# A change to a kernel

A Trainium2 kernel in raw Bass. Each change is traced through the code before it is run; then its result is given, and at the end why.

## The inputs

From the reference program:

~~~python
kernel_name = 'mk_lm_tower_d1_tok_ids768_r4_3e7bb3'
~~~

The reference program's inputs, by name, type and shape:

~~~text
x: int32 [64, 128]
fside_BSS_adj_cooc: float32 [64, 128, 128]
itok_BS_1_30519: int32 [64, 128]
fside_BSS_adj_het: float32 [64, 128, 128]
itok_BS_0_30521: int32 [64, 128]
fside_BSS_adj_isg: float32 [64, 128, 128]
itok_BS_1_30520: int32 [64, 128]
L0_tok_word_emb: float32 [30522, 192]
L0_tok_pos_emb: float32 [128, 192]
L0_tok_W_cooc: float32 [16, 192]
L0_tok_b_cooc: float32 [16]
L0_tok_W_het: float32 [16, 192]
L0_tok_b_het: float32 [16]
L0_tok_W_isg: float32 [16, 192]
L0_tok_b_isg: float32 [16]
L0_tok_W_proj: float32 [192, 240]
L0_tok_b_proj: float32 [192]
L0_tok_ln_gamma: float32 [192]
L0_tok_ln_beta: float32 [192]
L0_attn_w1: float32 [16, 3]
L0_attn_b1: float32 [16]
L0_attn_w2: float32 [16, 16]
L0_attn_b2: float32 [16]
L0_attn_w3: float32 [192, 16]
L0_attn_b3: float32 [192]
L0_attn_freq: float32 [16]
L0_attn_deltas_abs: float32 [192]
L0_attn_bias: float32 [192]
L0_ffn_Wr: float32 [8, 192]
L0_ffn_Wi: float32 [8, 768, 192]
L0_ffn_bi: float32 [8, 768]
L0_ffn_Wo: float32 [8, 192, 768]
L0_ffn_bo: float32 [8, 192]
~~~

## The kernel

This version passes the check below. Parts that the changes do not touch are left out, as marked.

~~~python
from contextlib import ExitStack
import concourse.bass as bass
from concourse import mybir
B, S, D = 64, 128, 192
V = 30522
GRAPHS, GD = 3, 16
E, F = 8, 768
D0 = 128
D1 = D - D0
PG = D1 + GRAPHS * GD
Q = 4
NQ = B // Q
FC = F // 128
WI, WO = 2 * F, FC * D
WE = WI + WO
UP, DOWN = WI + FC, WO + D
BLOB = UP + DOWN
XROW = 2 * D + 4
TS = 256
NT = (2 * B * S + E * (TS - 1)) // TS
NC = NT * TS // 128
CC = 8
NCH = D // CC
RING = 4
KG = GRAPHS * Q
QG = 4
GRP = QG * Q
NG = NQ // QG
XR = D // D1
HC = D // 2
PIECES = ((0, 8), (8, 24), (32, 32))
GROUPS = ((0, 32), (32, 32))
HALF = B // 2
W3 = 3
WB = 2
ROUNDS = -(-NT // WB)
FIRST = 3
AHEAD = 5
RX = 6
RY = 4
TG = 16
TB = B // TG
PICKS = 2 * TB
ID_0 = float((127 + 7 - B) * S)
NFFT = 2 * S
EPS_TOK, EPS_LN = 1e-12, 1e-5
TWO_PI = 6.283185307179586
# ... lines 48 to 50 left out
MAGIC = 12582912.0
SPARE = 2 * TS
LATE = 8
def tower(nc, t, out):
    fp32, bf16, i32, u32 = mybir.dt.float32, mybir.dt.bfloat16, mybir.dt.int32, mybir.dt.uint32
    ALU, ACT, AX = mybir.AluOpType, mybir.ActivationFunctionType, mybir.AxisListType
    ctx = ExitStack()
    with ctx:
        def sb(name, shape, dt=fp32):
            return ctx.enter_context(nc.sbuf_tensor(name, shape, dt))
        def sem(name):
            return ctx.enter_context(nc.semaphore(name))
        def repeat(ap, at, n):
            dims = [list(d) for d in ap.ap]
            dims.insert(at, [0, n])
            return bass.AP(tensor=ap.tensor, offset=ap.offset, ap=dims)
        def reverse(ap):
            dims = [list(d) for d in ap.ap]
            step, n = dims[-1]
            dims[-1] = [-step, n]
            return bass.AP(tensor=ap.tensor, offset=ap.offset + step * (n - 1), ap=dims)
        def after(eng, semaphore, value):
            if not isinstance(value, int) or value > 0:
                eng.wait_ge(semaphore, value)
        def steps(eng, n, body, first=1, last=0):
            for it in range(first):
                body(it)
            with eng.Fori(first, n - last) as it:
                body(it)
            for it in range(n - last, n):
                body(it)
        out_rows = out[0:B * S, :].rearrange("(b s) d -> b s d", s=S)
        kpad_d = nc.dram_tensor("kpad_d", (D, NFFT), fp32).ap()
        xtab_d = nc.dram_tensor("xtab_d", (B * S, XROW // 2), fp32).ap()
        blob_d = nc.dram_tensor("blob_d", (E, 128, BLOB), fp32).ap()
        def parts(room):
            up_w, down_w = room[:, 0:UP], room[:, UP:BLOB]
            return (up_w[:, 0:WI // 2].bitcast(bf16), up_w[:, WI // 2:WI].bitcast(bf16), up_w[:, WI:UP],
                    down_w[:, 0:WO // 2].bitcast(bf16), down_w[:, WO // 2:WO].bitcast(bf16), down_w[:, WO:DOWN])
# ... lines 90 to 137 left out
        U = U_room[:, 0:D * B]
# ... lines 139 to 155 left out
        def carve(n):
            at[0] += n
            assert at[0] <= 2 * GRAPHS * Q * D
            return rt[:, at[0] - n:at[0]]
# ... lines 160 to 163 left out
        def of_group(room, g):
            first, n = GROUPS[g]
            return room[:, E * first:E * (first + n)].rearrange("p (e b) -> p e b", e=E)
# ... lines 167 to 186 left out
        def sums(i):
            return bank[5 + i // 2][:, (i % 2) * NC:(i % 2 + 1) * NC]
# ... lines 189 to 191 left out
        def carve_h(n):
            at_h[0] += n
            assert at_h[0] <= D * B
            return flat[:, at_h[0] - n:at_h[0]]
# ... lines 196 to 203 left out
        bank = [ctx.enter_context(nc.psum_tensor(f"bank{i}", [128, 512], fp32)) for i in range(8)]
# ... lines 205 to 219 left out
        pool_turn = sem("pool_turn")
        sp_turn = sem("sp_turn")
        summed = sem("summed")
        colsum = sem("colsum")
        cs_ready = sem("cs_ready")
        emb_t = sem("emb_t")
# ... lines 226 to 237 left out
        w_lo = sem("w_lo")
        w_out = sem("w_out")
        toep_in = [sem(f"toep_in{s}") for s in range(RING)]
        turned = sem("turned")
# ... lines 242 to 256 left out
        router_mean = sem("router_mean")
        router_ready = sem("router_ready")
        exp_done = sem("exp_done")
        wts_done = sem("wts_done")
        hot_ready = sem("hot_ready")
        ranks = sem("ranks")
        eid_done = sem("eid_done")
        hot_q_ready = sem("hot_q_ready")
        hot_s_ready = sem("hot_s_ready")
        hot_p_ready = sem("hot_p_ready")
        pick_used = sem("pick_used")
        table = sem("table")
        ids_done = sem("ids_done")
        wi_in = [sem(f"wi_in{w}") for w in range(WB)]
        wo_in = [sem(f"wo_in{w}") for w in range(WB)]
        xg_in = [sem(f"xg_in{x}") for x in range(RX)]
        x_hi = sem("x_hi")
        x_lo = sem("x_lo")
        xg_t = sem("xg_t")
        xgT_ready = sem("xgT_ready")
        up = sem("up")
        gelu = sem("gelu")
        hid = sem("hid")
        down = sem("down")
        biased = sem("biased")
        yo_ready = sem("yo_ready")
        scat = [[sem(f"scat{h}{a}") for a in range(2)] for h in range(2)]
        block = ctx.enter_context(nc.Block())
        N_LOADS = 17
        def landed_by(q):
            return 16 * (q // 2 + 1)
        def store_expert(eng, e):
            eng.wait_ge(w_lo, e + 1)
            eng.dma_start(blob_d[bass.ds(e, 1), :, :].rearrange("e p x -> p (e x)"), blob[:, :]).then_inc(w_out, 16)
        @block.sync
        def _(sp):
            n = [0]
            def load(dst, src):
                n[0] += 1
                sp.dma_start(dst, src).then_inc(loaded, 16)
            sp.dma_start(ids_i[:, :, :], t["ids"].rearrange("p (j b) -> p j b", j=1 + GRAPHS)).then_inc(ids_in, 16)
            load(cst[:, :], t["cst"])
            load(wp0[:, :], t["WpT"][0:D0, :])
            load(wp1[:, :], t["WpT"][D0:D0 + PG, :])
            load(pos[:, :], t["pos"])
            load(bproj[:, :], t["b_proj"].partition_broadcast(128))
            load(scale_shift[:, :], t["gamma_beta"].partition_broadcast(128))
            pitch = 2 * GRAPHS * 128
            for c, first, rows in ((0, 0, D0), (1, 128 - D1, D1)):
                own = bass.AP(tensor=wg, offset=first * pitch + c * GRAPHS * 128 + D1,
                              ap=[[pitch, rows], [128 + GD, GRAPHS], [1, GD]])
                load(own, t["WgT"][c * D0:c * D0 + rows, :].rearrange("d (j g) -> d j g", j=GRAPHS))
            load(gbias[D1:PG, :], t["gbias"])
            for h in range(2):
                e = slice(h * E, (h + 1) * E)
                load(wr[:, h, e], t["WrT"][0:D0, :])
                load(wr[h * D1:(h + 1) * D1, 2, e], t["WrT"][D0:D, :])
            load(filt[:, 0, 0:3], t["filt"][0:D0, :])
            load(filt[0:D1, 1, 0:3], t["filt"][D0:D, :])
            load(net[:, 0:19 + D], t["net"])
            load(net[0:3, 19 + D:35 + D + S], t["net_in"])
            assert n[0] == N_LOADS, n[0]
            def load_adj(i, p):
                for j in range(GRAPHS):
                    sp.dma_start(adj_s[:, p, j, :, :].rearrange("p r h -> p (r h)"),
                                 t["adj"][j][bass.ds(i * Q, Q), :, :].rearrange("b (c r) h -> (b c) (r h)", r=Q)).then_inc(adj_in[p], 16)
            def load_expert(e):
                sp.dma_start(wst[:, :], t["wsrc"][bass.ds(e, 1), :, :].rearrange("e p x -> p (e x)")).then_inc(w_in, 16)
                bi, bo = parts(blob)[2], parts(blob)[5]
                sp.dma_start(bi, t["bi"][bass.ds(e, 1), :, :].rearrange("e p x -> p (e x)")).then_inc(w_in, 16)
                sp.dma_start(bo,
                              t["bo"][bass.ds(e, 1), :, :].rearrange("e o x -> o (e x)").to_broadcast([128, D])).then_inc(w_in, 16)
            load_adj(0, 0)
            load_adj(1, 1)
            load_expert(0)
            with sp.Fori(0, NQ // 2 - 1) as it:
                for p in range(2):
                    sp.wait_ge(colsum, 2 * it + p + 1)
                    load_adj(2 * it + p + 2, p)
                sp.wait_ge(w_out, 16 * (it + 1))
                sp.sem_inc(sp_turn, 1)
                load_expert(it + 1)
            sp.wait_ge(kready, 2)
            sp.dma_start(kpad_d[0:D0, :], kT[:, 0, :]).then_inc(kpad_stored, 16)
            sp.dma_start(kpad_d[D0:D, :], kT[0:D1, 1, :]).then_inc(kpad_stored, 16)
            sp.wait_ge(kpad_stored, 32)
            def load_toep(c, s):
                src = bass.AP(tensor=kpad_d.tensor, offset=c * (CC * NFFT), ap=[[1, 128], [NFFT, CC], [1, 128]])
                sp.dma_start(toep[:, s, :, :], src).then_inc(toep_in[s], 16)
            sp.wait_ge(gvec, NQ)
            for s in range(RING):
                load_toep(s, s)
            store_expert(sp, E - 1)
            with sp.Fori(1, NCH // RING) as it:
                for s in range(RING):
                    sp.wait_ge(turned, it * RING + s + 1 - RING)
                    load_toep(it * RING + s, s)
            def store_rows(g):
                sp.dma_start(out_rows[bass.ds(g * GRP, GRP), :, :].rearrange("b s d -> s b d"),
                             Hs[:, bass.ds(g * GRP, GRP), :]).then_inc(h_out, 16)
            def store_inputs(g):
                sp.wait_ge(wts_done, g // 2 + 1)
                sp.sem_inc(sp_turn, 1)
                sp.wait_ge(ln_done, QG * (g + 1))
                sp.sem_inc(sp_turn, 1)
                sp.dma_start(xtab_d[bass.ds(g * (GRP * S), GRP * S), :].rearrange("(b s) x -> s b x", s=S),
                             xrow_f[:, bass.ds(g * GRP, GRP), :]).then_inc(xrow_out, 16)
            sp.wait_ge(cast_done, 1)
            sp.dma_start(out[B * S:B * S + SPARE, :].rearrange("(a p) d -> p a d", p=128),
                         repeat(zero_f[:, 0, :], 1, SPARE // 128)).then_inc(h_out, 16)
            sp.wait_ge(conv_read, NCH)
            for g in range(NG):
                store_rows(g)
            for g in range(NG):
                store_inputs(g)
            sp.wait_ge(w_out, 16 * E)
            sp.wait_ge(xrow_out, 16 * NG)
            sp.wait_ge(eid_done, 1)
            def expert(q):
                return sp.value_load(eid[0:1, bass.ds(q, 1)], min_val=0, max_val=E - 1)
            def load_up(e, w):
                sp.dma_start(wbuf[w][:, 0:UP], blob_d[bass.ds(e, 1), :, 0:UP].rearrange("e p x -> p (e x)")).then_inc(wi_in[w], 16)
            def load_down(e, w):
                sp.dma_start(wbuf[w][:, UP:BLOB], blob_d[bass.ds(e, 1), :, UP:BLOB].rearrange("e p x -> p (e x)")).then_inc(wo_in[w], 16)
            for w in range(WB):
                load_up(expert(w), w)
                load_down(expert(w), w)
            def reload_up(q, w):
                e, held = expert(q), expert(q - WB)
                sp.wait_ge(gelu, FC // 2 * (q - WB + 1))
                sp.sem_inc(sp_turn, 1)
                with sp.If(e != held):
                    load_up(e, w)
                with sp.Else():
                    sp.sem_inc(wi_in[w], 16)
            def reload_down(q, w):
                e, held = expert(q), expert(q - WB)
                sp.wait_ge(biased, q - WB + 1)
                sp.sem_inc(sp_turn, 1)
                with sp.If(e != held):
                    load_down(e, w)
                with sp.Else():
                    sp.sem_inc(wo_in[w], 16)
            def reload(it):
                for w in range(WB):
                    q = WB * it + w
                    if isinstance(q, int) and q >= NT:
                        break
                    reload_up(q, w)
                    if not (isinstance(q, int) and q == WB):
                        reload_down(q - 1, 1 - w)
            reload(1)
            with sp.Fori(2, ROUNDS - 1) as it:
                reload(it)
            reload(ROUNDS - 1)
            reload_down(NT - 1, (NT - 1) % WB)
            sp.wait_ge(h_out, 16 * (NG + 1))
            for h in range(2):
                for a in range(2):
                    sp.wait_ge(scat[h][a], landed_by(NT - 1 - (NT - 1 - a) % 2))
        @block.gpsimd
        def _(pool):
            def gathers(i):
                p = i % 2
                if i > 0:
                    pool.wait_ge(ev_in[1 - p][0], 16 * Q * ((i - 1) // 2 + 1))
                after(pool, emb_t, i - 1)
                for b in range(Q):
# ... lines 425 to 435 left out
            pool.wait_ge(ids_in, 16)
            for i in range(NQ):
                gathers(i)
            for c in range(D0 // CC, NCH):
# ... lines 440 to 442 left out
            def fetch(q):
                after(pool, hid, q - RX + 1)
                for h in range(2):
                    pool.indirect_dma_start(xg_f[:, q % RX, h, :], None, xtab_d,
                                            bass.IndirectOffsetOnAxis(ap=id_g[:, 2 * q + h:2 * q + h + 1], axis=0)).then_inc(xg_in[q % RX], 16)
            def add_rows(q):
                before = held[q] if q in held else landed_by(q - 1)
                for h in range(2):
                    if q > 1:
                        pool.wait_ge(scat[h][q % 2], landed_by(q - 2))
                    if q > 0:
                        pool.wait_ge(scat[h][(q - 1) % 2], before)
                        pool.sem_inc(pool_turn, 1)
                pool.wait_ge(yo_ready, q + 1)
                for h in range(2):
                    pool.indirect_dma_start(out, bass.IndirectOffsetOnAxis(ap=id_s[:, 2 * q + h:2 * q + h + 1], axis=0), yo[:, q % RY, h, :], None,
                                            compute_op=ALU.add).then_inc(scat[h][q % 2], 16)
            pool.wait_ge(xrow_out, 16 * NG)
            pool.wait_ge(w_out, 16 * E)
            pool.wait_ge(ids_done, 1)
            for q in range(FIRST):
# ... lines 464 to 476 left out
        def _(pe):
            mm = nc.tensor.matmul
            pe.wait_ge(loaded, 16 * N_LOADS)
            mm(bank[7][0:16, 0:128], w1T, net_z, start=True, stop=True).then_inc(filt_step, 1)
            nc.tensor.transpose(bank[1][:, 0:128], pos[:, 0:D0], cst[:, 0:128])
            nc.tensor.transpose(bank[1][0:D1, 128:256], pos[:, D0:D], cst[:, 0:128]).then_inc(pos_t, 1)
            pe.wait_ge(pos_ts, 1)
            mm(bank[2][:, 0:D], posT0[:, :], wp0[:, :], start=True, stop=False)
            mm(bank[2][:, 0:D], posT1[:, :], wp1[0:D1, :], start=False, stop=True).then_inc(pos_t, 1)
            pe.wait_ge(cast_done, 1)
            for r in range(XR):
# ... lines 488 to 490 left out
            def filter_layer(n):
                pe.wait_ge(filt_in, n)
                if n == 1:
                    mm(bank[7][0:16, 128:256], w2T, sinb[:, 3, :], start=True, stop=True).then_inc(filt_step, 1)
                else:
                    mm(bank[7][:, 256:384], w3T[:, 0:D0], sinb[:, 4, :], start=True, stop=True)
                    mm(bank[7][0:D1, 384:512], w3T[:, D0:D], sinb[:, 4, :], start=True, stop=True).then_inc(filt_step, 1)
                    pe.wait_ge(kready, 2)
            def column_means(i, p):
                pe.wait_ge(summed, i + 1)
                after(pe, cs_ready, i)
                for j in range(GRAPHS):
                    k = p * KG + j * Q
                    last = mm(bank[0][:, k:k + Q], adj_s[:, p, j, 0, :], mean_w[:, :], start=True, stop=True)
                last.then_inc(colsum, 1)
            def turn_embeddings(it, i, p):
                after(pe, xt_ready, i)
                pe.wait_ge(emb_in[p], 16 * Q * (it + 1))
                for b in range(Q):
                    nc.tensor.transpose(bank[1][:, b * 128:(b + 1) * 128], emb_g[:, p, b, 0:D0], ident[:, :])
                    last = nc.tensor.transpose(bank[2][0:D1, b * 128:(b + 1) * 128], emb_g[:, p, b, D0:D], ident[:, :])
                last.then_inc(emb_t, 1)
            def graph_vectors(it, i, p):
                pe.wait_ge(cs_ready, i + 1)
                after(pe, gfeat_ready, i)
                for j in range(GRAPHS):
                    pe.wait_ge(ev_in[p][j], 16 * Q * (it + 1))
                    for b in range(Q):
                        k = j * Q + b
                        mm(bank[3][:, k:k + 1], ev_g[:, p, j, b, 0:D0], cs[:, p, k:k + 1], start=True, stop=True)
                        last = mm(bank[3][:, 16 + k:17 + k], ev_g[:, p, j, b, D - 128:D], cs[:, p, k:k + 1], start=True, stop=True)
                last.then_inc(gvec, 1)
            def graph_features(i):
                pe.wait_ge(gt_ready, i + 1)
                for j in range(GRAPHS):
                    for c in range(2):
                        last = mm(bank[3][:, 256:256 + Q], wg[:, c, j, :], gt_s[:, c, j * Q:(j + 1) * Q],
                                  start=j == 0 and c == 0, stop=j == GRAPHS - 1 and c == 1)
                last.then_inc(gfeat, 1)
            def project(i, p):
                after(pe, proj_read, i - 1)
                pe.wait_ge(gfeat_ready, i + 1)
                for b in range(Q):
                    ps = bank[4 + 2 * p + b // 2][:, (b % 2) * D:(b % 2 + 1) * D]
                    mm(ps, xt0[:, p, b * 128:(b + 1) * 128], wp0[:, :], start=True, stop=False)
                    last = mm(ps, xt1[0:PG, p, b * 128:(b + 1) * 128], wp1[:, :], start=False, stop=True)
                last.then_inc(proj, 1)
            def pair(it):
                for p in range(2):
                    i = 2 * it + p
                    opening = isinstance(it, int) and it == 0
                    turn_embeddings(it, i, p)
                    if not (isinstance(i, int) and i == NQ - 1):
                        column_means(i + 1, 1 - p)
                    graph_vectors(it, i, p)
                    graph_features(i)
                    if opening and p == 1:
                        filter_layer(2)
                    project(i, p)
                    if opening and p == 0:
                        filter_layer(1)
            column_means(0, 0)
            steps(pe, NQ // 2, pair, last=1)
            pe.wait_ge(rows_done, NQ)
            def chunk(it, s):
                c = it * RING + s
                pe.wait_ge(turned, c + 1)
                for k in range(CC):
                    n = 2 if k < CC - 1 else 1
                    last = mm(bank[6 + s % 2][:, k * B:(k + n) * B], tp[:, s % 2, k, :],
                              Ut[:, bass.ds(c * CC + k, n), :].rearrange("p c b -> p (c b)"), start=True, stop=True)
                last.then_inc(conv, 1)
            for s in range(RING):
                if s >= 2:
                    pe.wait_ge(conv_read, s - 1)
                chunk(0, s)
            with pe.Fori(1, NCH // RING) as it:
                for s in range(RING):
                    pe.wait_ge(conv_read, it * RING + s - 1)
                    chunk(it, s)
            def turn_quad(i):
# ... lines 572 to 575 left out
                for h in range(Q // 2):
                    b = i * Q + 2 * h
                    if i == 0 and h == 0:
                        pe.wait_ge(rest_done, NCH - D0 // CC)
                    for c, part in enumerate((Hs[:, b, 0:D0], Hs[:, b + 1, 0:D0], rest_h[:, b:b + 2, :].rearrange("p b d -> p (b d)"))):
# ... lines 581 to 583 left out
            def score(i):
                p = i % 2
                g = next(k for k, (first, n) in enumerate(GROUPS) if i * Q < first + n)
                pe.wait_ge(xnT_ready, i + 1)
                after(pe, chosen, g - 1)
                for h in range(Q // 2):
                    at_h = (i * Q - GROUPS[g][0] + 2 * h) * E
                    for r in range(XR):
                        last = mm(bank[3 + g % 2][:, at_h:at_h + 128], xnT[:, p, XR * h + r, :], wr[:, r, :], start=r == 0, stop=r == XR - 1)
                last.then_inc(logits, 1)
            def rank(g):
                pe.wait_ge(hot_ready, g + 1)
                first, n = GROUPS[g]
                place = bank[7][:, E * first:E * (first + n)]
                by_row = lambda ap: ap.rearrange("p e b -> p b e")
                mm(place, tri[:, :], by_row(of_group(ohb, g)), start=True, stop=False)
                last = mm(place, ones_b[:, :], by_row(of_group(cum, g)), start=False, stop=g == 0)
                for k in range(g):
                    ends = of_group(cum, k)[:, :, GROUPS[k][1] - 1]
                    last = mm(place, ones_b[:, :], repeat(ends, 1, n), start=False, stop=k == g - 1)
                last = mm(bank[0][:, 0:E], ones_b[:, :], of_group(cum, g)[:, :, n - 1], start=g == 0, stop=g == len(GROUPS) - 1)
                last.then_inc(ranks, 1)
            pe.wait_ge(router_ready, 1)
            turn_quad(0)
            for i in range(NQ):
                if i + 1 < NQ:
                    turn_quad(i + 1)
                score(i)
# ... lines 612 to 617 left out
            for x in (5, 6):
                mm(bank[x][:, 0:2 * NC], zero_b, ramp, start=True, stop=False)
            for g in range(TG):
                pe.wait_ge(hot_p_ready, g + 1)
                pe.wait_ge(hot_s_ready, g + 1)
                for i in range(PICKS):
                    last = mm(sums(i % TB), hot_p[:, g % 2, i // 2, :, i % 2], hot_s[:, g % 2, i // 2, :, i % 2], start=False, stop=False)
                last.then_inc(pick_used, 1)
            for x in (5, 6):
                last = mm(bank[x][:, 0:2 * NC], zero_b, ramp, start=False, stop=True)
            last.then_inc(table, 1)
            def idle_passes(n):
                for _ in range(n):
                    mm(bank[2][:, 0:128], zero_b, identb[:, :], start=True, stop=True)
            idle_passes(45)
            pe.wait_ge(ids_done, 1)
            idle_passes(40)
            xT_ps = bank[0][:, :].bitcast(bf16)
            def turn_rows(q):
                pe.wait_ge(x_lo, q + 1)
                for h in range(2):
                    for c in range(3):
                        last = nc.tensor.transpose(xT_ps[:, c * TS + h * 128:c * TS + h * 128 + 128],
                                                   xs[:, q % 2, h, c * 128:(c + 1) * 128], identb[:, :])
                last.then_inc(xg_t, 1)
            def up_tile(q):
# ... lines 644 to 648 left out
                for f in range(FC):
# ... lines 650 to 652 left out
                    a = slice(f * 128, (f + 1) * 128)
                    r = slice(F + f * 128, F + (f + 1) * 128)
                    mm(ps, hi[:, a], x0, start=True, stop=False)
                    mm(ps, hi[:, a], x2, start=False, stop=False)
                    mm(ps, lo[:, a], x0, start=False, stop=False)
                    mm(ps, hi[:, r], x1, start=False, stop=False)
                    last = mm(ps, lo[:, r], x1, start=False, stop=True)
                    if f % 2:
                        last.then_inc(up, 1)
            def down_tile(q):
                it, w = q // WB, q % W3
                hi, lo = parts(wbuf[q % WB])[3:5]
                pe.wait_ge(wo_in[q % WB], 16 * (it + 1))
                pe.wait_ge(hid, q + 1)
                after(pe, biased, q - W3 + 1)
                for h in range(2):
                    ps = bank[5 + w][:, h * D:(h + 1) * D]
                    for f in range(FC):
                        c = slice(f * D, (f + 1) * D)
                        n = slice(h * 128, (h + 1) * 128)
                        mm(ps, hh[w][:, f, n], hi[:, c], start=f == 0, stop=False)
                        mm(ps, hh[w][:, f, n], lo[:, c], start=False, stop=False)
                        last = mm(ps, hl[w][:, f, n], hi[:, c], start=False, stop=f == FC - 1)
                last.then_inc(down, 1)
            turn_rows(0)
            for q in range(NT):
                up_tile(q)
                if q + 1 < NT:
                    turn_rows(q + 1)
                if q > 0:
                    down_tile(q - 1)
            down_tile(NT - 1)
        @block.scalar
        def _(act):
            f = nc.scalar.activation
            act.wait_ge(pos_t, 1)
            f(posT0[:, :], bank[1][:, 0:128], ACT.Copy)
            f(posT1[:, :], bank[1][0:D1, 128:256], ACT.Copy).then_inc(pos_ts, 1)
            def filter_sine(n):
                act.wait_ge(filt_arg, n + 1)
                f(sinb[:, 3 + n, :], sinb[:, 2, :], ACT.Sin).then_inc(filt_in, 1)
            def filter_decay():
                trow = cst[:, 512:640]
                f(dec[:, 0, :], trow, ACT.Exp, scale=filt[:, 0, 3:4])
                f(dec[0:D1, 1, :], trow[0:D1, :], ACT.Exp, scale=filt[0:D1, 1, 3:4]).then_inc(dec_done, 1)
            filter_sine(0)
            act.wait_ge(cast_done, 1)
            act.wait_ge(loaded, 16 * N_LOADS)
            def column_copy(i, p):
                act.wait_ge(colsum, i + 1)
                after(act, gvec, i - 1)
                f(cs[:, p, :], bank[0][:, p * KG:(p + 1) * KG], ACT.Copy).then_inc(cs_ready, 1)
            def embedding_copy(i, p):
                act.wait_ge(emb_t, i + 1)
                after(act, proj, i - 1)
                f(xt0[:, p, :], bank[1][:, :], ACT.Copy)
                f(xt1[0:D1, p, :], bank[2][0:D1, :], ACT.Copy).then_inc(xt_ready, 1)
            def graphs(i, p):
                act.wait_ge(gvec, i + 1)
                f(gt_s[:, 0, :], bank[3][:, 0:KG], ACT.Copy)
                f(gt_s[:, 1, :], bank[3][:, 16:16 + KG], ACT.Copy).then_inc(gt_ready, 1)
                act.wait_ge(gfeat, i + 1)
                f(xt1[D1:PG, p, :].rearrange("p (b s) -> p b s", b=Q), repeat(bank[3][D1:PG, 256:256 + Q], 2, 128), ACT.Relu,
                  bias=gbias[D1:PG, :]).then_inc(gfeat_ready, 1)
            def normal(i, p):
                act.wait_ge(ln_ready, i + 1)
                for b in range(Q):
                    last = f(Ut[:, :, bass.ds(i * Q + b, 1)].rearrange("p c b -> p (c b)"),
                             Hs[:, bass.ds(i * Q + b, 1), :].rearrange("p b d -> p (b d)"), ACT.Identity,
                             scale=ln2[:, p, 0, b:b + 1], bias=ln2[:, p, 1, b:b + 1])
                last.then_inc(rows_done, 1)
            def split_hi(e):
                act.wait_ge(w_in, 48 * (e + 1))
                f(parts(blob)[0], wst[:, 0:WI], ACT.Copy)
                f(parts(blob)[3], wst[:, WI:WE], ACT.Copy).then_inc(w_hi, 1)
            def pairs(it):
                for p in range(2):
                    i = 2 * it + p
                    embedding_copy(i, p)
                    if not (isinstance(i, int) and i == NQ - 1):
                        column_copy(i + 1, 1 - p)
                    graphs(i, p)
                    if isinstance(i, int) and i == 0:
                        filter_decay()
                        filter_sine(1)
                    if p:
                        split_hi(it)
                    if not (isinstance(i, int) and i == 0):
                        normal(i - 1, 1 - p)
                if not (isinstance(it, int) and it > 0):
                    store_expert(act, it)
            column_copy(0, 0)
            steps(act, NQ // 2, pairs, last=1)
            def turn(it, s):
                act.wait_ge(toep_in[s], 16 * (it + 1))
                after(act, conv, it * RING + s - 1)
                f(tp[:, s % 2, :, :], reverse(toep[:, s, :, :]), ACT.Copy).then_inc(turned, 1)
            turn(0, 0)
            turn(0, 1)
            normal(NQ - 1, 1)
            for s in range(2, RING):
                turn(0, s)
            with act.Fori(1, NCH // RING) as it:
                for s in range(RING):
                    turn(it, s)
            def seeds(k):
                first, n = PIECES[k]
                b = slice(first, first + n)
                act.wait_ge(var_ready, k + 1)
                f(seed[:, 1, b], seed[:, 0, b], ACT.Sqrt, scale=-2.0).then_inc(seed_ready, 1)
            def turned_for(b):
                return max(0, min(NQ, -(-((b + 1) * XROW // 2 - 72 * B) // (Q * D1))))
            def row_part(b):
                if b % Q == 0:
                    act.wait_ge(moments_done, next(k for k, (first, n) in enumerate(PIECES) if b < first + n) + 1)
                last = f(xrow_f[:, b, 0:D], Hs[:, b, :], ACT.Identity, scale=ln3[:, 0, b:b + 1], bias=ln3[:, 1, b:b + 1])
                if b % Q == Q - 1:
                    last.then_inc(ln_done, 1)
            def turned_parts(i):
                p = i % 2
                src = (bank[1], bank[2]) if p == 0 else (bank[5], bank[6])
                act.wait_ge(xn_t, i + 1)
                after(act, logits, i - 1)
                f(xnT[:, p, 0:4, :], src[0][:, :].rearrange("p (c n) -> p c n", c=4), ACT.Copy)
                f(xnT[:, p, 4:6, :], src[1][:, 0:256].rearrange("p (c n) -> p c n", c=2), ACT.Copy).then_inc(xnT_ready, 1)
            def gap_exp(h):
                act.wait_ge(gap_ready, h + 1)
                b = slice(h * HALF, (h + 1) * HALF)
                f(wsm[:, 1, b], wsm[:, 0, b], ACT.Exp).then_inc(exp_done, 1)
            f(junk[:, :], mean_w[:, 0:1], ACT.Sqrt)
            done = 0
            for i in range(NQ):
                turned_parts(i)
                if i in (0, 5, 12):
                    seeds((0, 5, 12).index(i))
                if i == NQ - 1:
                    gap_exp(0)
                while done < min(3 * (i - 1), 8 + 3 * max(0, i - 6)):
                    assert turned_for(done) <= i + 1
                    row_part(done)
                    done += 1
            for b in range(done, B):
                if b == done + 14:
                    gap_exp(1)
                row_part(b)
            f(junk[:, :], mean_w[:, 0:1], ACT.Gelu)
            for g in range(TG):
                act.wait_ge(hot_q_ready, g + 1)
                after(act, pick_used, g - 1)
                for k in range(2):
                    m = slice(k * TB // 2, (k + 1) * TB // 2)
                    last = f(hot_s[:, g % 2, m, :, :], hot_q[:, g % 2, m, :, :], ACT.Copy, scale=powers[:, k, g:g + 1])
                last.then_inc(hot_s_ready, 1)
            def row_hi(q):
                act.wait_ge(xg_in[q % RX], 32 * (q // RX + 1))
                after(act, xg_t, q - 1)
                f(xs[:, q % 2, :, 0:D], xg_f[:, q % RX, :, 0:D], ACT.Copy).then_inc(x_hi, 1)
            row_hi(0)
            act.wait_ge(h_out, 16 * (NG + 1))
            def hidden(q, w):
                bi = parts(wbuf[q % WB])[2]
                for c in range(0, FC, 2):
                    act.wait_ge(up, FC // 2 * q + c // 2 + 1)
                    for d in (c, c + 1):
                        ps = bank[2 + c // 2][:, (d % 2) * TS:(d % 2 + 1) * TS]
                        f(hh[w][:, d, :], ps, ACT.Gelu, bias=bi[:, d:d + 1])
                        last = f(hf[w][:, d, :], ps, ACT.Gelu, bias=bi[:, d:d + 1])
                    last.then_inc(gelu, 1)
            for q in range(NT):
                if q + 1 < NT:
                    row_hi(q + 1)
                after(act, down, q - W3 + 1)
                hidden(q, q % W3)
        @block.vector
        def _(dve):
# ... lines 828 to 856 left out
            def filter_argument(n):
                dve.wait_ge(filt_step, n + 1)
                fence()
                v.tensor_scalar(sinb[:, 0, :], bank[7][0:16, n * 128:(n + 1) * 128], net_cols[:, n:n + 1], net_cols[:, 2:3], ALU.add, ALU.mult)
                fence()
                v.tensor_scalar(sinb[:, 1, :], sinb[:, 0, :], 1.0 / TWO_PI, MAGIC, ALU.mult, ALU.add)
                fence()
                v.tensor_scalar(sinb[:, 1, :], sinb[:, 1, :], MAGIC, None, ALU.subtract)
                src = sinb[:, 0, :]
                if n:
                    dve.wait_ge(filt_in, n)
                for c in (C1, C2, C3):
                    fence()
                    v.scalar_tensor_tensor(sinb[:, 2, :], sinb[:, 1, :], -c, src, ALU.mult, ALU.add)
                    src = sinb[:, 2, :]
                fence()
                v.tensor_scalar(sinb[:, 2, :], sinb[:, 2, :], 3.1415925, -3.1415925, ALU.min, ALU.max).then_inc(filt_arg, 1)
            def filter_taps():
                dve.wait_ge(filt_step, 3)
                dve.wait_ge(dec_done, 1)
                for c, n in ((0, D0), (1, D1)):
                    kk = kT[0:n, c, 0:S]
                    v.tensor_scalar(kk, bank[7][0:n, 256 + 128 * c:384 + 128 * c], filt[0:n, c, 1:2], 1.0 / NFFT, ALU.add, ALU.mult)
                    fence()
                    v.tensor_tensor(kk, kk, dec[0:n, c, :], ALU.mult)
                    fence()
                    v.tensor_tensor(kT[0:n, c, S - 1:S], kT[0:n, c, S - 1:S], filt[0:n, c, 2:3], ALU.add).then_inc(kready, 1)
            dve.wait_ge(pos_t, 2)
            v.tensor_tensor(posb[:, :], bank[2][:, 0:D], bproj[:, :], ALU.add).then_inc(pos_done, 1)
            dve.wait_ge(router_mean, 1)
            for h in range(2):
                e = slice(h * E, (h + 1) * E)
                half = slice(h * D1, (h + 1) * D1)
                v.tensor_tensor(wr[:, h, e], wr[:, h, e], bank[5][:, e], ALU.subtract)
                last = v.tensor_tensor(wr[half, 2, e], wr[half, 2, e], bank[5][half, e], ALU.subtract)
            last.then_inc(router_ready, 1)
            def rsqrt(n, out_ap, eps):
                y, t, x = rs[:, 0, 0:n], rs[:, 1, 0:n], rs[:, 2, 0:n]
                v.tensor_scalar(x, mv[:, 0:n, 1], eps, None, ALU.add)
                fence()
                v.tensor_scalar(y.bitcast(i32), x.bitcast(i32), 1, None, ALU.logical_shift_right)
                v.tensor_scalar(x, x, -0.5, None, ALU.mult)
                fence()
                v.tensor_scalar(y.bitcast(i32), y.bitcast(i32), -1.0, float(0x5F3759DF), ALU.mult, ALU.add)
                for step in range(3):
                    fence()
                    v.tensor_tensor(t, y, y, ALU.mult)
                    fence()
                    v.tensor_tensor(t, t, x, ALU.mult)
                    fence()
                    v.scalar_tensor_tensor(out_ap if step == 2 else y, t, 1.5, y, ALU.add, ALU.mult)
                fence()
            def aggregate(n):
                fence()
                for b in range(n):
                    v.bn_aggr(mv[:, b, :], stats[:, b, :])
                fence()
            def moments(n, src):
                for b in range(n):
                    v.bn_stats(stats[:, b, :], src(b))
                aggregate(n)
            def rows(i, p):
                dve.wait_ge(proj, i + 1)
                for h in range(Q // 2):
                    last = v.tensor_tensor(ys[:, p, 2 * h:2 * h + 2, :], bank[4 + 2 * p + h][:, 0:2 * D].rearrange("p (b d) -> p b d", b=2),
                                           repeat(posb[:, :], 1, 2), ALU.add)
                last.then_inc(proj_read, 1)
                fence()
                moments(Q, lambda b: ys[:, p, b, :])
                rsqrt(Q, ln1[:, :], EPS_TOK)
                h = lambda b: Hs[:, bass.ds(i * Q + b, 1), :].rearrange("p b d -> p (b d)")
                for b in range(Q):
                    v.scalar_tensor_tensor(ys[:, p, b, :], ys[:, p, b, :], mv[:, b, 0:1], gamma[:, :], ALU.subtract, ALU.mult)
                fence()
                for b in range(Q):
                    v.scalar_tensor_tensor(h(b), ys[:, p, b, :], ln1[:, b:b + 1], beta[:, :], ALU.mult, ALU.add)
                fence()
                moments(Q, h)
                after(dve, rows_done, i - 1)
                rsqrt(Q, ln2[:, p, 0, :], EPS_LN)
                v.scalar_tensor_tensor(ln2[:, p, 1, :], mv[:, 0:Q, 0], -1.0, ln2[:, p, 0, :], ALU.mult, ALU.mult).then_inc(ln_ready, 1)
                fence()
            def split_lo(e):
                dve.wait_ge(w_hi, e + 1)
                hi_up, lo_up, _, hi_down, lo_down, _ = parts(blob)
                v.tensor_tensor(lo_up, wst[:, 0:WI], hi_up, ALU.subtract)
                v.tensor_tensor(lo_down, wst[:, WI:WE], hi_down, ALU.subtract).then_inc(w_lo, 1)
            def row_sums(i, p, turn):
                dve.wait_ge(adj_in[p], 16 * GRAPHS * turn)
                a = adj_s[:, p, :, :, :]
                v.tensor_tensor(a[:, :, 0:2, :], a[:, :, 0:2, :], a[:, :, 2:4, :], ALU.add)
                fence()
                v.tensor_tensor(a[:, :, 0, :], a[:, :, 0, :], a[:, :, 1, :], ALU.add).then_inc(summed, 1)
            row_sums(0, 0, 1)
            row_sums(1, 1, 1)
            filter_argument(0)
            def pairs(it):
                if not (isinstance(it, int) and it == NQ // 2 - 1):
                    row_sums(2 * it + 2, 0, it + 2)
                rows(2 * it, 0)
                if isinstance(it, int) and it == 0:
                    filter_argument(1)
                    filter_taps()
                if not (isinstance(it, int) and it > 0):
                    split_lo(it)
                if not (isinstance(it, int) and it == NQ // 2 - 1):
                    row_sums(2 * it + 3, 1, it + 2)
                rows(2 * it + 1, 1)
            steps(dve, NQ // 2, pairs, last=1)
            split_lo(E - 1)
            fence()
            v.memset(seg[:, :, :], 1.0)
            fence()
            v.memset(seg[:, :, 0:1], 0.0)
            def add_conv(it, s):
                c = it * RING + s
                dve.wait_ge(conv, c + 1)
                h = Hs[:, :, bass.ds(c * CC, CC)]
                v.tensor_tensor(h, h, bank[6 + s % 2][:, :].rearrange("p (c b) -> p b c", b=B), ALU.add).then_inc(conv_read, 1)
            fence()
            def block_stats(r, places):
                for b in places:
                    v.bn_stats(hstats[:, b, r, :], Hs[:, b:b + 1, r * D1:(r + 1) * D1].rearrange("p b d -> p (b d)"))
            per = D1 // CC
            with dve.Fori(0, per // RING) as it:
                for s in range(RING):
                    add_conv(it, s)
            for c in range(per, NCH):
                add_conv(c // RING, c % RING)
                fence()
                r, k = c // per - 1, c % per
                if r == 0:
                    block_stats(0, range(B * k // per, B * (k + 1) // per))
                elif k < per - 1:
                    block_stats(1, range(B * k // (per - 1), B * (k + 1) // (per - 1)))
            fence()
            def variances(k):
                first, n = PIECES[k]
                block_stats(2, range(first, first + n))
                fence()
                for b in range(first, first + n):
                    v.bn_aggr(hmv[:, b, :], hstats[:, b, :, :])
                fence()
                b = slice(first, first + n)
                v.tensor_scalar(seed[:, 0, b], hmv[:, b, 1], EPS_LN, -0.5, ALU.add, ALU.mult).then_inc(var_ready, 1)
            def scales(k):
                first, n = PIECES[k]
                b = slice(first, first + n)
                dve.wait_ge(seed_ready, k + 1)
                t = rs[:, 0, 0:n]
                v.reciprocal(seed[:, 2, b], seed[:, 1, b])
                fence()
                v.tensor_tensor(t, seed[:, 2, b], seed[:, 2, b], ALU.mult)
                fence()
                v.tensor_tensor(t, t, seed[:, 0, b], ALU.mult)
                fence()
                v.scalar_tensor_tensor(ln3[:, 0, b], t, 1.5, seed[:, 2, b], ALU.add, ALU.mult)
                fence()
                v.scalar_tensor_tensor(ln3[:, 1, b], hmv[:, b, 0], -1.0, ln3[:, 0, b], ALU.mult, ALU.mult).then_inc(moments_done, 1)
            def choices(g):
                first, n = GROUPS[g]
                b = slice(first, first + n)
                dve.wait_ge(logits, (first + n) // Q)
                lg = bank[3 + g % 2][:, 0:n * E].rearrange("p (b e) -> p b e", b=n)
                rev = repeat(rev_e[:, :], 1, n)
                src = lg
                for k in range(2):
                    v.tensor_reduce(best[:, k, 0:n], src, AX.X, ALU.max)
                    fence()
                    v.tensor_tensor(pick[:, 0, 0:n, :], src, repeat(best[:, k, 0:n], 2, E), ALU.is_equal)
                    fence()
                    v.tensor_tensor(pick[:, 0, 0:n, :], pick[:, 0, 0:n, :], rev, ALU.mult)
                    fence()
                    v.tensor_reduce(best[:, 2 + k, 0:n], pick[:, 0, 0:n, :], AX.X, ALU.max)
                    fence()
                    v.tensor_tensor(oh[:, k, b, :], rev, repeat(best[:, 2 + k, 0:n], 2, E), ALU.is_equal)
                    fence()
                    if k == 0:
                        v.scalar_tensor_tensor(pick[:, 1, 0:n, :], oh[:, 0, b, :], -3.0e38, lg, ALU.mult, ALU.add).then_inc(chosen, 1)
                        fence()
                        src = pick[:, 1, 0:n, :]
                v.tensor_tensor(wsm[:, 0, b], best[:, 1, 0:n], best[:, 0, 0:n], ALU.subtract)
            def hot_sum(g):
                first, n = GROUPS[g]
                b = slice(first, first + n)
                flat_e = lambda ap: ap.rearrange("p e b -> p (e b)")
                v.tensor_tensor(of_group(ohb, g).rearrange("p e b -> p b e"), oh[:, 0, b, :], oh[:, 1, b, :], ALU.add)
                fence()
                v.tensor_tensor_scan(flat_e(of_group(cum, g)), flat_e(seg), flat_e(of_group(ohb, g)), 0.0,
                                     ALU.mult, ALU.add).then_inc(hot_ready, 1)
            def gaps(h):
                b = slice(h * HALF, (h + 1) * HALF)
                v.tensor_tensor(wsm[:, 0, b], wsm[:, 0, b], ln3[:, 0, b], ALU.mult).then_inc(gap_ready, 1)
            def shares(h):
                b = slice(h * HALF, (h + 1) * HALF)
                dve.wait_ge(exp_done, h + 1)
                v.tensor_scalar(wsm[:, 2, b], wsm[:, 1, b], 1.0, None, ALU.add)
                fence()
                v.reciprocal(wsm[:, 3, b], wsm[:, 2, b])
                fence()
                v.tensor_copy(xrow_f[:, b, D], wsm[:, 3, b])
                v.scalar_tensor_tensor(xrow_f[:, b, D + 1], wsm[:, 1, b], 1.0, wsm[:, 3, b], ALU.subtract, ALU.mult).then_inc(wts_done, 1)
# ... lines 1059 to 1099 left out
            def one_hot(out, places, g, width):
                here = places[:, g, :, :].rearrange("p k (m i) -> p (k m) i", i=2)
                return v.tensor_tensor(out, repeat(iota_r[:, 0:width, :], 1, PICKS // 2), repeat(here, 2, width), ALU.is_equal)
# ... lines 1103 to 1142 left out
            fence()
            dve.sem_inc(ids_done, 1)
            def row_lo(q):
                dve.wait_ge(x_hi, q + 1)
                rows, split = xg_f[:, q % RX, :, :], xs[:, q % 2, :, :]
                v.tensor_tensor(split[:, :, D:D + D1], rows[:, :, D0:D], split[:, :, D0:D], ALU.subtract)
                v.tensor_tensor(split[:, :, D + D1:2 * D], rows[:, :, 0:D0], split[:, :, 0:D0], ALU.subtract).then_inc(x_lo, 1)
            def transposed(q, w):
                dve.wait_ge(xg_t, q + 1)
                v.tensor_copy(xgT[:, w, :, :], bank[0][:, :].bitcast(bf16)[:, 0:3 * TS].rearrange("p (c n) -> p c n", c=3)).then_inc(xgT_ready, 1)
            def weights(q, w):
                for h in range(2):
                    v.scalar_tensor_tensor(wk[:, w, h:h + 1], xg_f[:, q % RX, h, D + 1:D + 2], row_k[:, 2 * q + h:2 * q + h + 1],
                                           xg_f[:, q % RX, h, D:D + 1], ALU.mult, ALU.add)
            def split_hidden(q, w, blocks):
                for c in blocks:
                    dve.wait_ge(gelu, FC // 2 * q + c // 2 + 1)
                    last = v.tensor_tensor(hl[w][:, c:c + 2, :], hf[w][:, c:c + 2, :], hh[w][:, c:c + 2, :], ALU.subtract)
                return last
            def bias_out(q):
                w, x = q % W3, q % RY
                for h in range(2):
                    if q >= RY:
                        dve.wait_ge(scat[h][q % 2], landed_by(q - RY))
                dve.wait_ge(down, q + 1)
                v.tensor_tensor(yo[:, x, :, :], bank[5 + w][:, 0:2 * D].rearrange("p (h d) -> p h d", h=2),
                                repeat(parts(wbuf[q % WB])[5], 1, 2), ALU.add).then_inc(biased, 1)
                fence()
                for h in range(2):
                    last = v.tensor_scalar(yo[:, x, h, :], yo[:, x, h, :], wk[:, w, h:h + 1], None, ALU.mult)
                last.then_inc(yo_ready, 1)
# ... lines 1174 to 1190 left out
def kernel(**inputs):
    import numpy as np
    import concourse.bacc as bacc
    from concourse.bass_utils import run_bass_kernel_spmd
    a = {k: np.asarray(x) for k, x in inputs.items()}
    L = "L0_tok_"
# ... lines 1197 to 1200 left out
    cst = np.concatenate([np.eye(128, dtype=np.float32), (r[:, None] < r[None, :]).astype(np.float32),
                          np.tile(np.arange(256, dtype=np.float32), (128, 1)), np.tile(t[::-1], (128, 1)), r[:, None],
# ... lines 1203 to 1226 left out
    }
    nc = bacc.Bacc("TRN2", target_bir_lowering=False, num_devices=1)
    feeds, handles = {}, {}
    for name, x in arrays.items():
        feeds[f"in_{name}"] = np.ascontiguousarray(x)
        handles[name] = nc.dram_tensor(f"in_{name}", x.shape, mybir.dt.from_np(x.dtype), kind="ExternalInput").ap()
    handles["adj"] = [handles[f"adj{j}"] for j in range(GRAPHS)]
    out = nc.dram_tensor("out_0", (B * S + SPARE, D), mybir.dt.float32, kind="ExternalOutput").ap()
# ... lines 1235 to 1238 left out
~~~

## The check

Each version is built for the chip and then run in the instruction-level simulator with its race detector on. The run must end, and the outputs must be finite and agree with the reference within bounds. A version can fail by a data race, a semaphore race, a deadlock, NaN or inf, wrong values, a read of memory that it has not written, or a refusal by the build. The simulator fills memory that was never written with NaN and refuses most reads of bytes that still belong to an earlier tile.

## Change 1, to the kernel above

~~~diff
--- before.py
+++ after.py
@@ -329,13 +329,24 @@
             load_adj(0, 0)
             load_adj(1, 1)
             load_expert(0)
-            with sp.Fori(0, NQ // 2 - 1) as it:
+            with sp.Fori(0, E // 2 - 1) as it:
                 for p in range(2):
                     sp.wait_ge(colsum, 2 * it + p + 1)
                     load_adj(2 * it + p + 2, p)
-                sp.wait_ge(w_out, 16 * (it + 1))
-                sp.sem_inc(sp_turn, 1)
-                load_expert(it + 1)
+                    sp.wait_ge(w_out, 16 * (2 * it + p + 1))
+                    sp.sem_inc(sp_turn, 1)
+                    load_expert(2 * it + p + 1)
+            sp.wait_ge(colsum, E - 1)
+            load_adj(E, 0)
+            sp.wait_ge(w_out, 16 * (E - 1))
+            sp.sem_inc(sp_turn, 1)
+            load_expert(E - 1)
+            sp.wait_ge(colsum, E)
+            load_adj(E + 1, 1)
+            with sp.Fori(E // 2, NQ // 2 - 1) as it:
+                for p in range(2):
+                    sp.wait_ge(colsum, 2 * it + p + 1)
+                    load_adj(2 * it + p + 2, p)
             sp.wait_ge(kready, 2)
             sp.dma_start(kpad_d[0:D0, :], kT[:, 0, :]).then_inc(kpad_stored, 16)
             sp.dma_start(kpad_d[D0:D, :], kT[0:D1, 1, :]).then_inc(kpad_stored, 16)
@@ -346,7 +357,6 @@
             sp.wait_ge(gvec, NQ)
             for s in range(RING):
                 load_toep(s, s)
-            store_expert(sp, E - 1)
             with sp.Fori(1, NCH // RING) as it:
                 for s in range(RING):
                     sp.wait_ge(turned, it * RING + s + 1 - RING)
@@ -725,7 +735,7 @@
                 act.wait_ge(w_in, 48 * (e + 1))
                 f(parts(blob)[0], wst[:, 0:WI], ACT.Copy)
                 f(parts(blob)[3], wst[:, WI:WE], ACT.Copy).then_inc(w_hi, 1)
-            def pairs(it):
+            def pairs(it, prepared):
                 for p in range(2):
                     i = 2 * it + p
                     embedding_copy(i, p)
@@ -735,14 +745,19 @@
                     if isinstance(i, int) and i == 0:
                         filter_decay()
                         filter_sine(1)
-                    if p:
-                        split_hi(it)
+                    if not prepared:
+                        split_hi(i)
                     if not (isinstance(i, int) and i == 0):
                         normal(i - 1, 1 - p)
-                if not (isinstance(it, int) and it > 0):
-                    store_expert(act, it)
+                    if not prepared:
+                        store_expert(act, i)
             column_copy(0, 0)
-            steps(act, NQ // 2, pairs, last=1)
+            pairs(0, False)
+            with act.Fori(1, E // 2) as it:
+                pairs(it, False)
+            with act.Fori(E // 2, NQ // 2 - 1) as it:
+                pairs(it, True)
+            pairs(NQ // 2 - 1, True)
             def turn(it, s):
                 act.wait_ge(toep_in[s], 16 * (it + 1))
                 after(act, conv, it * RING + s - 1)
@@ -950,20 +965,26 @@
             row_sums(0, 0, 1)
             row_sums(1, 1, 1)
             filter_argument(0)
-            def pairs(it):
+            def pairs(it, prepared):
                 if not (isinstance(it, int) and it == NQ // 2 - 1):
                     row_sums(2 * it + 2, 0, it + 2)
                 rows(2 * it, 0)
                 if isinstance(it, int) and it == 0:
                     filter_argument(1)
                     filter_taps()
-                if not (isinstance(it, int) and it > 0):
-                    split_lo(it)
+                if not prepared:
+                    split_lo(2 * it)
                 if not (isinstance(it, int) and it == NQ // 2 - 1):
                     row_sums(2 * it + 3, 1, it + 2)
                 rows(2 * it + 1, 1)
-            steps(dve, NQ // 2, pairs, last=1)
-            split_lo(E - 1)
+                if not prepared:
+                    split_lo(2 * it + 1)
+            pairs(0, False)
+            with dve.Fori(1, E // 2) as it:
+                pairs(it, False)
+            with dve.Fori(E // 2, NQ // 2 - 1) as it:
+                pairs(it, True)
+            pairs(NQ // 2 - 1, True)
             fence()
             v.memset(seg[:, :, :], 1.0)
             fence()
~~~

### Trace

1. The hunks in order.
 a. Sync engine: `Fori(0, NQ // 2 - 1)` with one expert per trip becomes `Fori(0, E // 2 - 1)` with two, then a straight-line part, then `Fori(E // 2, NQ // 2 - 1)` with adjacency loads only. It touches `adj_s`, `wst`, `blob`, and the semaphores `colsum`, `w_out`, `w_in`, `adj_in`, `sp_turn`.
 b. Sync engine: `store_expert(sp, E - 1)` is removed (`w_lo`, `w_out`, `blob_d`).
 c. Scalar: `pairs(it, prepared)`; `split_hi(i)` and `store_expert(act, i)` now run inside the `p` loop (`w_in`, `w_hi`, `w_lo`, `w_out`).
 d. Scalar: `steps` is replaced by `pairs(0)`, loops 1..3 and 4..6, and `pairs(7)`.
 e. Vector: `split_lo(2 * it)` after the first `rows`, `split_lo(2 * it + 1)` after the second.
 f. Vector: the same split of loops; the trailing `split_lo(E - 1)` is removed.

2. Hunk a, counts. With E = 8 and NQ = 16, the first loop has `it` 0..2. Trip 0: wait `colsum` 1, load_adj(2,0), wait `w_out` 16, load_expert(1); wait `colsum` 2, load_adj(3,1), wait `w_out` 32, load_expert(2). Trip 2 ends with load_adj(7,1), `w_out` 96, load_expert(6). Straight line: `colsum` 7, load_adj(8,0), `w_out` 112, load_expert(7), `colsum` 8, load_adj(9,1). Last loop, `it` 4..6: load_adj 10..15 with `colsum` 9..14. Every adjacency set 2..15 and every expert 1..7 is loaded once, with the old `colsum` thresholds. The counts close.

3. Hunks b, c, e, f, counts. Scalar `i` covers 0..7 unprepared, so eight stores bring `w_out` to 128 = 16 * E, the value that the tail waits for. `split_hi(e)` waits 48 * (e + 1) on `w_in`, three loads per expert. Vector `split_lo` covers 0..7 in order. The removed Sync store is replaced by the Scalar store of expert 7 in pair 3. Is `blob` overwritten too early? `load_expert(e + 1)` follows `w_out` 16 * (e + 1), which needs store e landed, and the store follows `w_lo`, which follows `w_hi`. The totals and the reuse of `wst` and `blob` close.

4. The place of the store in Scalar's stream. The new line is inside `for p in range(2)`, so in `pairs(0, False)` the order for p = 0 is `embedding_copy(0, 0)`, `column_copy(1, 1)`, `graphs(0, 0)`, `filter_decay()`, `filter_sine(1)`, `split_hi(0)`, then `store_expert(act, 0)`. That begins with `eng.wait_ge(w_lo, e + 1)`, that is `w_lo` >= 1. Only after it come `embedding_copy(1, 1)` and `graphs(1, 1)`. Before the change the store of expert 0 came after both values of p. Question: can `w_lo` reach 1 without anything of p = 1 on Scalar?

5. Producer of `w_lo` 1. It is `split_lo(0)` on Vector, whose last `tensor_tensor` has `.then_inc(w_lo, 1)`. Vector's `pairs(0, False)` runs `row_sums(2, 0, 2)`, `rows(0, 0)`, `filter_argument(1)`, `filter_taps()`, then `split_lo(0)`.
 - `row_sums(2, 0, 2)` waits `adj_in[0]` 96: load_adj(2,0) follows `colsum` 1, given by PE `column_means(0, 0)`. Met.
 - `rows(0, 0)` waits `proj` 1: PE `project(0, 0)` needs `gfeat_ready` 1 from `graphs(0, 0)`. Met.
 - `filter_argument(1)` waits `filt_step` 2, given by PE `filter_layer(1)` after `project(0)`, with `filt_in` 1 from `filter_sine(0)`. Met. It gives `filt_arg` 2, so Scalar's `filter_sine(1)` passes and gives `filt_in` 2.
 - `filter_taps()` opens with `dve.wait_ge(filt_step, 3)`.

6. Producer of `filt_step` 3. The increments are the opening PE matmul (1), `filter_layer(1)` (2) and the `else` branch of `filter_layer(2)` (3). `filter_layer(2)` is called under `if opening and p == 1:`, after `graph_features(i)` with i = 1. PE's p = 1 of pair 0 runs:
 - `turn_embeddings(0, 1, 1)`: `xt_ready` 1 is there from `embedding_copy(0, 0)`; the gathers for `emb_in[1]` lie partly in left-out lines, and the argument needs nothing from them.
 - `column_means(2, 0)`: waits `summed` 3 and `cs_ready` 2; the latter comes from `column_copy(1, 1)` in Scalar's p = 0.
 - `graph_vectors(0, 1, 1)`: `cs_ready` 2 and `gfeat_ready` 1, giving `gvec` 2.
 - `graph_features(1)`: `pe.wait_ge(gt_ready, i + 1)`, that is `gt_ready` >= 2.

7. Producer of `gt_ready` 2. The printed increment is in Scalar's `graphs`, one per call: `f(gt_s[:, 1, :], ...).then_inc(gt_ready, 1)`. The second call is `graphs(1, 1)`, which step 4 places behind the wait for `w_lo` 1. The cycle is therefore:
 - Scalar at `store_expert(act, 0)` waits for `w_lo` 1 from Vector;
 - Vector at `filter_taps` waits for `filt_step` 3 from PE;
 - PE at `graph_features(1)` waits for `gt_ready` 2 from Scalar's `graphs(1, 1)`.
 Could an engine pass its own wait? The Trainium skill gives each engine its own instruction stream, and Scalar's and Vector's queues as strict FIFO; PE's reorder window moves only weight loads, while matmuls stay in program order. So none of the three later calls can overtake.

8. Was that cycle absent before? Formerly Scalar ran `graphs(1, 1)` before its first `w_lo` wait, since the old `store_expert(act, it)` stood after the p loop. PE then passed `graph_features(1)`, ran `filter_layer(2)`, and Vector went on to `split_lo(0)`. `split_hi(1)` at p = 1 is a second new dependence: it waits for `w_in` 96, which needs store 0, but that too follows the blocked point.

9. Remaining places. Sync stands at `w_out` 16 after load_adj(2,0) and frees nothing in the cycle: PE needs `summed` 3, which has come already. Pairs 1 to 3 contain no filter work (`isinstance(it, int) and it == 0` guards it), so the cycle is confined to pair 0. Up to the stop, the new order makes no unordered access to `wst` or `blob`: `split_hi(0)` follows `w_in` 48 and `split_lo(0)` never starts.

10. Weighing. The counts, buffer reuse and removed blocks agree. The fault is the wait cycle of step 7, fixed by program order on three engines and so met on every schedule, in the first pair. Nothing in the new operands points to a refusal or an earlier race. The forecast is a run that stops with Scalar, Vector and PE waiting on each other.

Verdict before the run: it deadlocks (chance of passing: 3 in 100).

### Result

The version deadlocked.

~~~text
DeadlockException: Deadlock detected!
simulate(): machine quiescent with 37 timeline(s) still parked — deadlock:
  Core 0: DVE waits for PE, PE waits for ACT, ACT waits for DVE.
  The program has branches, so an instruction said to be still to come may never run.
  Core 0: DVE is stuck at I-12227 (EventSemaphore, just before kernel.py:894): filt_step (Sem103) is 2 and must be >= 3. PE I-3189 (Matmult, kernel.py:507) would add 1, but comes 7 instructions after I-3181, where PE is stuck.
  Core 0: PE is stuck at I-3181 (Matmult, kernel.py:537): gt_ready (Sem130) is 1 and must be >= 2. AC
~~~

## Trying a fix

Steps 4 to 7 found this fault: DVE holds at `filt_step` 2 of 3, PE at `gt_ready` 1 of 2, and ACT, whose line is cut off, waits for DVE. A repair must give `w_lo` 1 before `filter_taps()`, yet after `filter_argument(1)`, which `filter_sine(1)` and so `split_hi(0)` need.

~~~diff
--- before.py
+++ after.py
@@ -972,7 +972,8 @@
                 if isinstance(it, int) and it == 0:
                     filter_argument(1)
-                    filter_taps()
                 if not prepared:
                     split_lo(2 * it)
+                if isinstance(it, int) and it == 0:
+                    filter_taps()
                 if not (isinstance(it, int) and it == NQ // 2 - 1):
                     row_sums(2 * it + 3, 1, it + 2)
~~~

`filter_argument(1)` releases `filter_sine(1)` and `split_hi(0)`; `split_lo(0)` then gives `w_lo` 1, so the store of expert 0 issues and `graphs(1, 1)` frees PE for `filt_step` 3. Later, `load_adj(3, 1)` needs only store 0, and `split_lo(1)` follows `kready` 2 and `project(1, 1)` without a cycle. No count or operand changes. The remaining risk is a race or an aliased room behind left-out lines, which the stop hid; it looks small. Chance of passing: 87 in 100.

The patched version passed the check.

The run confirms that with `split_lo(0)` ahead of `filter_taps()` the ring is gone and the later pairs end correctly; the patched version was not run on a chip. It cures the fault and keeps all of change 1, but `filter_taps()`, and PE's `kready` wait, now stand behind expert 0's load and split.

"A repair must give `w_lo` 1 before `filter_taps()`" is false: Scalar's first store could follow `graphs(1, 1)`. "Yet after `filter_argument(1)`" holds only while `split_hi(0)` follows `filter_sine(1)`. "Needs only store 0" is false: `load_adj(3, 1)` also waits for `colsum` 2.

## Why change 1 failed

The deciding rule comes from the code: each engine runs its waits in program order, so a wait is safe only if its producer needs nothing that stands behind it. Before change 1 the store stood after the p loop, so `graphs(1, 1)` came ahead of Scalar's first `w_lo` wait, and `split_lo(0)` could stand behind `filter_taps()`.

The Trainium skill's separate instruction streams give the same ring on a chip, which would hang there (not run).

The trace in hindsight. Steps 4 to 7 hold and decided it. The left-out gathers, mentioned in step 6, did not block: PE got past `turn_embeddings` to `graph_features(1)`. The first run stopped in pair 0 and left the later pairs and the counts of steps 2 and 3 untested; the patched version ran through them and passed with every load and store that those steps count unchanged.

To carry over. When a wait is moved earlier in one engine's stream, follow its producer through every wait ahead of it on the other engines, including one-time work in the opening trip, and see whether any needs a later instruction of the moved engine.
